# Per-tile transpose of x3 moved from the tensor engine to 32x32 vector-engine transposes through a new SBUF buffer, with the mix and the scalar-engine steps reordered

A Trainium2 kernel in raw Bass, reviewed for correctness before it was run.

## The reference

~~~python
import numpy as np
import jax
import jax.numpy as jnp
def _softmax(x, axis=-1):
    return jax.nn.softmax(x, axis=axis)
def _gelu(x):
    return jax.nn.gelu(x, approximate=True)
def _silu(x):
    return jax.nn.silu(x)
def _sigmoid(x):
    return jax.nn.sigmoid(x)
def _layernorm(x, axis=-1, eps=1e-05):
    m = jnp.mean(x, axis=axis, keepdims=True)
    v = jnp.var(x, axis=axis, keepdims=True)
    return (x - m) / jnp.sqrt(v + eps)
def _scatter_add(tgt, idx, src, axis=0):
    return tgt.at[idx].add(src)
def _segment_sum(src, seg, n):
    return jax.ops.segment_sum(src, seg, n)
kernel_name = 'mk_cond_resid_d4_seqx_r8_130fcc'
def setup_inputs(seed: int=0):
    np.random.seed(seed)
    _w = jnp.asarray
    def _rec_inputs():
        import jax
        import jax.numpy as jnp
        _rk = jax.random.key(seed)
        x = -0.0003929 + 0.9999 * jax.random.normal(jax.random.fold_in(_rk, 1), (128, 32, 512), jnp.float32)
        _lenS = 32 - jax.random.randint(jax.random.fold_in(_rk, 7), (128,), 0, max(1, 32 // 4) + 1, jnp.int32)
        _lenS2 = 32 - jax.random.randint(jax.random.fold_in(_rk, 8), (128,), 0, max(1, 32 // 4) + 1, jnp.int32)
        itok_B_78_3631 = jax.random.randint(jax.random.fold_in(_rk, 11), (128,), 78, 454, jnp.int32)
        itok_B_0_15 = jax.random.randint(jax.random.fold_in(_rk, 12), (128,), 0, 16, jnp.int32)
        itok_B_2_6 = jax.random.randint(jax.random.fold_in(_rk, 13), (128,), 2, 7, jnp.int32)
        return (x, itok_B_78_3631, itok_B_0_15, itok_B_2_6)
    x, itok_B_78_3631, itok_B_0_15, itok_B_2_6 = _rec_inputs()
    def _L0_cond_setup():
        import math
        import jax, jax.numpy as jnp
        import numpy as np
        B, H, N, L = (16, 32, 64, 512)
        DT_MIN, DT_MAX = (0.001, 0.1)
        def _get_kernel(log_dt, C, log_A_real, A_imag, length):
            dt = jnp.exp(log_dt)
            Cc = C[..., 0] + 1j * C[..., 1]
            A = -jnp.exp(log_A_real) + 1j * A_imag
            dtA = A * dt[:, None]
            Ct = Cc * (jnp.exp(dtA) - 1.0) / A
            P = dtA[:, :, None] * jnp.arange(length, dtype=jnp.float32)
            K = 2.0 * jnp.einsum('hn,hnl->hl', Ct, jnp.exp(P)).real
            return K
        key = jax.random.key(seed)
        ks = jax.random.split(key, 5)
        u = jax.random.normal(ks[0], (B, H, L), dtype=jnp.float32)
        log_dt = jax.random.uniform(ks[1], (H,), dtype=jnp.float32) * (math.log(DT_MAX) - math.log(DT_MIN)) + math.log(DT_MIN)
        C = jax.random.normal(ks[2], (H, N, 2), dtype=jnp.float32)
        log_A_real = jnp.log(0.5 * jnp.ones((H, N), dtype=jnp.float32))
        A_imag = math.pi * jnp.broadcast_to(jnp.arange(N, dtype=jnp.float32), (H, N))
        D = jax.random.normal(ks[3], (H,), dtype=jnp.float32)
        length = jax.random.randint(ks[4], (B,), 1, L + 1, dtype=jnp.int32)
        return {'u': u, 'log_dt': log_dt, 'C': C, 'log_A_real': log_A_real, 'A_imag': A_imag, 'D': D, 'length': length}
    _L0_cond_all = _L0_cond_setup()
    _L0_cond_in = {k: v for k, v in _L0_cond_all.items() if k in ('log_dt', 'C', 'log_A_real', 'A_imag', 'D')}
    del _L0_cond_all
    def _L1_cond_setup():
        import jax, jax.numpy as jnp
        import numpy as np
        B, C, T = (64, 32, 512)
        S, D = (16, 32)
        key = jax.random.key(seed)
        k1, k2, k3 = jax.random.split(key, 3)
        x = jax.random.normal(k1, (B, C, T), dtype=jnp.float32)
        condition = jax.random.randint(k2, (B,), 0, S, dtype=jnp.int64)
        bound = float(np.sqrt(6.0 / C))
        weights = jax.random.uniform(k3, (S, C, D), dtype=jnp.float32, minval=-bound, maxval=bound)
        return {'x': x, 'condition': condition, 'weights': weights}
    _L1_cond_all = _L1_cond_setup()
    _L1_cond_in = {k: v for k, v in _L1_cond_all.items() if k in ('weights',)}
    del _L1_cond_all
    def _L2_cond_setup():
        import jax, jax.numpy as jnp
        import numpy as np
        NUM_CONDITIONS = 16
        IN_CH = 32
        OUT_CH = 32
        B = 64
        T = 512
        key = jax.random.key(seed)
        k_x, k_w, k_c = jax.random.split(key, 3)
        x = jax.random.normal(k_x, (B, IN_CH, T), dtype=jnp.float32)
        bound = float(np.sqrt(6.0 / IN_CH))
        weights = jax.random.uniform(k_w, (NUM_CONDITIONS, IN_CH, OUT_CH), dtype=jnp.float32, minval=-bound, maxval=bound)
        condition = jax.random.randint(k_c, (B,), 0, NUM_CONDITIONS, dtype=jnp.int64)
        return {'x': x, 'weights': weights, 'condition': condition}
    _L2_cond_all = _L2_cond_setup()
    _L2_cond_in = {k: v for k, v in _L2_cond_all.items() if k in ('weights',)}
    del _L2_cond_all
    def _L3_cond_setup():
        import jax, jax.numpy as jnp
        import numpy as np
        B, N, H, F = (4, 64, 512, 1376)
        L, R, RANK = (1, 16, 16)
        SCALE = 0.5
        key = jax.random.key(seed)
        ks = jax.random.split(key, 12)
        nrm = lambda k, shape, fan: jax.random.normal(k, shape, jnp.float32) * fan ** (-0.5)
        inp = {'x': jax.random.normal(ks[0], (B, N, H), jnp.float32), 'W_gate': nrm(ks[1], (F, H), H), 'W_up': nrm(ks[2], (F, H), H), 'W_down': nrm(ks[3], (H, F), F), 'A_gate': nrm(ks[4], (L, R, RANK, H), H), 'B_gate': nrm(ks[5], (L, R, F, RANK), RANK), 'A_up': nrm(ks[6], (L, R, RANK, H), H), 'B_up': nrm(ks[7], (L, R, F, RANK), RANK), 'A_down': nrm(ks[8], (L, R, RANK, F), F), 'B_down': nrm(ks[9], (L, R, H, RANK), RANK), 'lora_indices': jax.random.randint(ks[10], (B,), 0, R), 'layer_idx': 0}
        return inp
    _L3_cond_all = _L3_cond_setup()
    _L3_cond_in = {k: v for k, v in _L3_cond_all.items() if k in ('W_gate', 'W_up', 'W_down', 'A_gate', 'B_gate', 'A_up', 'B_up', 'A_down', 'B_down')}
    del _L3_cond_all
    return {'x': x, 'itok_B_78_3631': itok_B_78_3631, 'itok_B_0_15': itok_B_0_15, 'itok_B_2_6': itok_B_2_6, 'L0_cond_log_dt': _L0_cond_in['log_dt'], 'L0_cond_C': _L0_cond_in['C'], 'L0_cond_log_A_real': _L0_cond_in['log_A_real'], 'L0_cond_A_imag': _L0_cond_in['A_imag'], 'L0_cond_D': _L0_cond_in['D'], 'L1_cond_weights': _L1_cond_in['weights'], 'L2_cond_weights': _L2_cond_in['weights'], 'L3_cond_W_gate': _L3_cond_in['W_gate'], 'L3_cond_W_up': _L3_cond_in['W_up'], 'L3_cond_W_down': _L3_cond_in['W_down'], 'L3_cond_A_gate': _L3_cond_in['A_gate'], 'L3_cond_B_gate': _L3_cond_in['B_gate'], 'L3_cond_A_up': _L3_cond_in['A_up'], 'L3_cond_B_up': _L3_cond_in['B_up'], 'L3_cond_A_down': _L3_cond_in['A_down'], 'L3_cond_B_down': _L3_cond_in['B_down']}
def reference(x, itok_B_78_3631, itok_B_0_15, itok_B_2_6, L0_cond_log_dt, L0_cond_C, L0_cond_log_A_real, L0_cond_A_imag, L0_cond_D, L1_cond_weights, L2_cond_weights, L3_cond_W_gate, L3_cond_W_up, L3_cond_W_down, L3_cond_A_gate, L3_cond_B_gate, L3_cond_A_up, L3_cond_B_up, L3_cond_A_down, L3_cond_B_down):
    import jax
    import jax.numpy as jnp
    def _L0_cond_ref(u, log_dt, C, log_A_real, A_imag, D, length):
        import math
        import jax, jax.numpy as jnp
        import numpy as np
        B, H, N, L = (16, 32, 64, 512)
        DT_MIN, DT_MAX = (0.001, 0.1)
        def _get_kernel(log_dt, C, log_A_real, A_imag, length):
            dt = jnp.exp(log_dt)
            Cc = C[..., 0] + 1j * C[..., 1]
            A = -jnp.exp(log_A_real) + 1j * A_imag
            dtA = A * dt[:, None]
            Ct = Cc * (jnp.exp(dtA) - 1.0) / A
            P = dtA[:, :, None] * jnp.arange(length, dtype=jnp.float32)
            K = 2.0 * jnp.einsum('hn,hnl->hl', Ct, jnp.exp(P)).real
            return K
        Bq, Hq, Lq = u.shape
        K = _get_kernel(log_dt, C, log_A_real, A_imag, Lq)
        n = 2 * Lq
        kf = jnp.fft.rfft(K, n=n)
        uf = jnp.fft.rfft(u, n=n)
        y = jnp.fft.irfft(uf * kf[None], n=n)[..., :Lq]
        y = y + u * D[:, None]
        mask = (jnp.arange(Lq)[None, :] < length[:, None]).astype(u.dtype)
        return y * mask[:, None, :]
    def _L1_cond_ref(x, condition, weights):
        import jax, jax.numpy as jnp
        import numpy as np
        B, C, T = (64, 32, 512)
        S, D = (16, 32)
        W = weights[condition]
        return jnp.einsum('bct,bcd->bdt', x, W)
    def _L2_cond_ref(x, weights, condition):
        import jax, jax.numpy as jnp
        import numpy as np
        NUM_CONDITIONS = 16
        IN_CH = 32
        OUT_CH = 32
        B = 64
        T = 512
        W = weights[condition]
        return jnp.einsum('bct,bcd->bdt', x, W)
    def _L3_cond_ref(x, W_gate, W_up, W_down, A_gate, B_gate, A_up, B_up, A_down, B_down, lora_indices, layer_idx):
        import jax, jax.numpy as jnp
        import numpy as np
        B, N, H, F = (4, 64, 512, 1376)
        L, R, RANK = (1, 16, 16)
        SCALE = 0.5
        def lora_add(base, inp, A, B):
            Ab = A[layer_idx][lora_indices]
            Bb = B[layer_idx][lora_indices]
            t = jnp.einsum('bri,bni->bnr', Ab, inp)
            return base + jnp.einsum('bor,bnr->bno', Bb, t) * SCALE
        gate = lora_add(jnp.einsum('bnh,fh->bnf', x, W_gate), x, A_gate, B_gate)
        up = lora_add(jnp.einsum('bnh,fh->bnf', x, W_up), x, A_up, B_up)
        act = jax.nn.silu(gate) * up
        down = lora_add(jnp.einsum('bnf,hf->bnh', act, W_down), act, A_down, B_down)
        return down
    x = x + _L0_cond_ref(x, L0_cond_log_dt, L0_cond_C, L0_cond_log_A_real, L0_cond_A_imag, L0_cond_D, itok_B_78_3631)
    x = x + _L1_cond_ref(x, itok_B_0_15, L1_cond_weights)
    x = x + _L2_cond_ref(x, L2_cond_weights, itok_B_0_15)
    x = x + _L3_cond_ref(x, L3_cond_W_gate, L3_cond_W_up, L3_cond_W_down, L3_cond_A_gate, L3_cond_B_gate, L3_cond_A_up, L3_cond_B_up, L3_cond_A_down, L3_cond_B_down, itok_B_2_6, 0)
    return x
_drawn_inputs = setup_inputs
def setup_inputs(seed=0):
    import zlib
    import numpy as np
    out = dict(_drawn_inputs(seed))
    spreads = {'L0_cond_log_A_real': (-0.6931471824645996, 0.2)}
    factors = {}
    for name, (base, spread) in spreads.items():
        noise = np.random.default_rng([zlib.crc32(name.encode()), seed]).standard_normal(out[name].shape)
        drawn = base * np.exp(spread * noise) if base else spread * noise
        out[name] = jnp.asarray(drawn.astype(out[name].dtype))
    for name, factor in factors.items():
        out[name] = (out[name] * factor).astype(out[name].dtype)
    return out
~~~

## The kernel before

This version passed the check below.

Parts that the change does not touch are left out, as marked.

~~~python
import math
from contextlib import ExitStack
import concourse.bass as bass
from concourse import mybir
ALU = mybir.AluOpType
ACT = mybir.ActivationFunctionType
F32 = mybir.dt.float32
F32R = mybir.dt.float32r
I32 = mybir.dt.int32
SP, ACTE = mybir.EngineType.SP, mybir.EngineType.Activation
B, C, T = 128, 32, 512
NS = 64
NCOND = 16
F = 1376
NA, RANK = 16, 16
P = 128
KT = T // P
FT = -(-F // P)
FTAIL = F - (FT - 1) * P
FP = FT * P
UI, UN = 32, T // 32
GB = P // C
NG = 2
BB = NG * GB
TB = BB * C
NBLK = B // BB
WGU = 2 * KT * FP
TN = GB * C
NT = B // GB
PAIRS = ((8, 11), (0, 4), (4, 8))
FW = {q: min(b * P, F) - a * P for q, (a, b) in enumerate(PAIRS)}
NAG = 2 * GB * RANK
KW = 2 * F + NAG
OFF_U = F + NAG
NAD = GB * RANK
DW = NAD + T + NAD
DH = (NAD + T) // 2
WA, WAD, WB, WBD = RANK * 2 * KT, RANK * FT, FT * 2 * P, T
WDJ = ((0, 4), (4, 8), (8, 11))
NW = 2 * KT + len(WDJ)
ROUND = 12582912.0
PIC = 3.1415925
# ... lines 43 to 46 left out
K_ID, K_BLK = 0, 128
K_N = 384
K_T, K_PU, K_PV, K_S = 0, 512, 528, 560
K_PN = 568
NTP = 4
NUW = 6
NWE, NUE = 6, 10
NW_KF, NW_T, NW_MLP = 4, 40, 30
UCOLS, VCOLS = C * UN, C * UI
X_SB = UCOLS
X_SBH = UCOLS + C
X_V = UCOLS + 2 * C
X_COS = X_V + VCOLS
X_CB = X_COS + UCOLS
X_N = X_CB + C
def cond_resid_kernel(nc, xT, x, lens, idx, ssm, dskip, cst, cstp, w1t, w2, wall, ta, tad, tb, tbd, out):
    kpad = nc.dram_tensor("kpad", (C, P + T), F32, kind="Internal").ap()
    x1p = nc.dram_tensor("x1p", (B * C, T), F32, kind="Internal").ap()
    tm_d = nc.dram_tensor("tm_d", (NCOND, C, 2, C), F32, kind="Internal").ap()
    x1p_bct = x1p.rearrange("(b c) t -> b c t", c=C)
    ctx = ExitStack()
    with ctx:
        def sem(name):
            return ctx.enter_context(nc.semaphore(name))
        def sbin(stack):
            return lambda name, shape, dt=F32: stack.enter_context(nc.sbuf_tensor(name, shape, dt))
        ps = ctx.enter_context(nc.psum_tensor("ps", [P, 8, 512], F32))
        gub = [ps[:, n, :] for n in range(4)]
        atp = ps[:, 4, :]
        misc = ps[:, 5, :]
        acc = [ps[:, 6 + n, 0:DH] for n in range(2)]
        yp = [ps[:, n, :] for n in range(4)]
# ... lines 79 to 92 left out
        wbd = sb("wbd", [P, 2, 2, P], F32R)
        wg_hi, wg_raw, wg_lo = split_buffers("wg", [P, KT, KW])
        with ExitStack() as early:
            ua = sbin(early)("ua", [P, NUW, 2, KT * B])
        wd_hi = sbin(ctx)("wd_hi", [P, FT, DW], F32R)
        with ExitStack() as early:
            ub = sbin(early)("ub", [P, NUW, 2, KT * B])
        with ExitStack() as raw_only:
            wd_raw = sbin(raw_only)("wd_raw", [P, FT, DW])
# ... lines 102 to 111 left out
        brs = [sb("braw0", [P, 4 * 2 * P])]
        bdraw = sb("bdraw", [P, T])
        mask = sb("mask", [P, GB * RANK])
        agraw = sb("agraw", [P, GB * WA])
        adraw = sb("adraw", [P, GB * WAD])
        x1_hi, xa, x1_lo = split_buffers("x1", [P, T])
        x1s = [x1_hi, x1_lo]
        xb = sb("xb", [P, T])
        prep = ExitStack()
        sb = sbin(prep)
        csp = sb("csp", [P, K_PN])
        pk = sb("pk", [P, 5, C])
        dsk = sb("dsk", [1, C])
        xs = sb("xs", [P, X_N])
        kk = sb("kk", [P, X_N])
        ex = sb("ex", [P, C, UN + UI])
        sm = sb("sm", [P, 24, C])
        two_k = sb("two_k", [P, 2, C], I32)
        zer = sb("zer", [C, P])
        kf = sb("kf", [UN, C, UI])
        prep.close()
        conv = ExitStack()
        sb = sbin(conv)
        tr = sb("tr", [P, NTP, 2, T])
        yo = sb("yo", [P, 2, 2, T])
        ux = sb("ux", [P, C // 2 - 2 * NUW, 2, KT * B])
        conv.close()
        sb = sbin(ctx)
        brs.append(sb("braw1", [P, 4 * 2 * P]))
        bst = sb("bst", [P, 2, 4 * 2 * P], F32R)
        bdst = sb("bdst", [P, T], F32R)
        x3n = sb("x3n", [P, 2, T])
        x3s = [sb("x3_hi", [P, KT, TN], F32R), sb("x3_lo", [P, KT, TN], F32R)]
        act_t = sb("act_t", [P, T])
        ats = [sb("at_hi", [P, T], F32R), sb("at_lo", [P, T], F32R)]
        tm = sb("tm", [P, 2, P])
        ts2 = [sb("t_hi", [P, 2, P], F32R), sb("t_lo", [P, 2, P], F32R)]
        tr2 = sb("tr2", [P, 2, P])
        tdm = sb("tdm", [P, P])
        tdr = sb("tdr", [P, P])
        tds = [sb("td_hi", [P, P], F32R), sb("td_lo", [P, P], F32R)]
        outb = sb("outb", [P, T])
        names = """pk cst cstp small lens w12 zer kf kout wm wms tst tt0 tt1 tt2 tt3 x0
            a1 da dch ph tg kuv kps whi wlo wlv y
            ev yst0 yst1 wz msk
            xin xsum x1hi x1lo wbd x3mm x3n x3t x3hi x3lo
            ag aghi aglo ad adhi adlo b0 b1 bhi blo bd bdhi bdlo
            bfree la tm tmt thi2 tlo2 gu silu mul att ahi alo td tdm tdt tdhi tdlo accd evac ost""".split() + [
            f"wl{n}" for n in range(NW)] + [f"u{q}" for q in range(C // 2)]
        s = {n: sem("s_" + n) for n in names}
        def at(eng, value):
            return value if isinstance(value, int) else eng.snap(value)
        ident = cs[:, K_ID:K_ID + P]
        tvals = csp[:, K_T:K_T + T]
        def u_pair(q):
            return (ub[:, q] if q < NUW else ua[:, q - NUW] if q < 2 * NUW else ux[:, q - 2 * NUW])
        def load_toeplitz(eng, q):
            src = kpad[2 * q:2 * q + 2, 0:T]
            src = bass.AP(src.tensor, src.offset, [[1, P], [P + T, 2], [1, T]])
            eng.dma_start(tr[:, q % NTP], src).then_inc(s[f"tt{q % NTP}"], 16)
        def load_u(eng, q):
            eng.dma_start(u_pair(q), xT[2 * q:2 * q + 2].rearrange("c p w -> p c w")).then_inc(s[f"u{q}"], 16)
        def entries(engine, i, which, count, lo, hi):
            row = ixs[0:1, bass.ds((i * 2 + which) * BB + lo, hi - lo)]
            _, values = nc.values_load_multi_w_load_instructions(row, engines=(engine,), min_val=0, max_val=count - 1)
            return [bass.ds(v, 1) for v in values]
        pu = csp[:, K_PU:K_PU + UN]
# ... lines 179 to 183 left out
        def at_end(n):
            return x3s[n][:].rearrange("p k n -> p (k n)")
        def w_part(gate_up, down, n):
            if n < 2 * KT:
                u, k = n // KT, n % KT
                return gate_up[:, k, u * OFF_U:u * OFF_U + F]
            j0, j1 = WDJ[n - 2 * KT]
            return down[:, j0:j1, NAD:NAD + T]
        def w_hbm(n):
            if n < 2 * KT:
                return wall[:, n * FP:n * FP + F]
            j0, j1 = WDJ[n - 2 * KT]
            return wall[:, WGU + j0 * T:WGU + j1 * T].rearrange("p (j t) -> p j t", t=T)
        def ad_slot(tile, p):
# ... lines 198 to 202 left out
        def ag_from(u):
            return agraw[:].rearrange("p (b r u k) -> p u k b r", b=GB, u=2, k=KT)[:, u]
        def ad_view(tile, p):
            return ad_slot(tile, p).rearrange("p j (b r) -> p j b r", r=RANK)
# ... lines 207 to 216 left out
        def _(sp):
# ... lines 218 to 309 left out
            def alongside(q):
                if q < 2 * KT - NWE:
                    load_w(NWE + q)
                if 1 <= q <= C // 2 - NUE:
                    load_u(sp, NUE + q - 1)
                if q == NUW - 1:
                    for n in range(2 * KT, NW):
                        load_w(n)
                if q == NUW + 1:
# ... lines 319 to 414 left out
        def _(act):
            def w_high(chunks):
                for n in chunks:
                    act.wait_ge(s[f"wl{n}"], 16)
                    nc.scalar.activation(w_part(wg_hi, wd_hi, n), w_part(wg_raw, wd_raw, n), ACT.Copy
                                         ).then_inc(s["whi"], 1)
            act.wait_ge(s["zer"], 1)
            act.dma_start(kpad[:, 0:P - 1], zer[:, 0:P - 1]).then_inc(s["kout"], 16)
            act.wait_ge(s["da"], 1)
            nc.scalar.activation(sm[:, 4, :], sm[:, 2, :], ACT.Tanh, scale=0.5).then_inc(s["a1"], 1)
            act.wait_ge(s["cstp"], 16)
            for h in range(C):
                last = nc.scalar.activation(ex[:, h, :], csp[:, K_PU:K_PU + UN + UI], ACT.Exp, scale=sm[:, 2, h:h + 1])
            last.then_inc(s["a1"], 1)
            w_high((0,))
            act.wait_ge(s["ph"], 2)
            nc.scalar.activation(xs[:, X_COS:X_N], xs[:, X_COS:X_N], ACT.Sin, bias=csp[:, K_S + 4:K_S + 5], scale=-1.0)
            nc.scalar.activation(xs[:, 0:X_V], xs[:, 0:X_V], ACT.Sin).then_inc(s["tg"], 1)
            nc.scalar.activation(xs[:, X_V:X_COS], xs[:, X_V:X_COS], ACT.Sin, bias=csp[:, K_S + 3:K_S + 4]
                                 ).then_inc(s["tg"], 1)
            act.wait_ge(s["wm"], 1)
            wm3 = wmp.rearrange("c (s d) -> c s d", d=C)
            nc.scalar.activation(wms[:, :, 0, :].bitcast(F32R), wm3, ACT.Copy).then_inc(s["wms"], 1)
            w_high(range(1, NWE))
            act.wait_ge(s["kf"], 1)
            act.dma_start(kpad[:, P - 1:P - 1 + T].rearrange("h (i j) -> i h j", j=UI), kf[:]).then_inc(s["kout"], 16)
            w_high(range(NWE, 2 * KT))
            act.wait_ge(s["y"], 4 * NUW)
            w_high(range(8, NW))
            copy = nc.scalar.activation
            def x1_high(t):
                act.wait_ge(s["xsum"], t + 1)
                copy(x1_hi[:], xa[:], ACT.Copy).then_inc(s["x1hi"], 1)
            def x3_copy(t, p):
                act.wait_ge(s["x3mm"], t + 1)
                copy(x3n[:, p, :], misc, ACT.Copy).then_inc(s["x3n"], 1)
            def x3_high(t):
                act.wait_ge(s["x3t"], t + 1)
                copy(x3s[0][:].rearrange("p k n -> p (k n)"), misc, ACT.Copy).then_inc(s["x3hi"], 1)
            def ag_high(t, first=False):
                act.wait_ge(s["ag"], (t + 1) * 16 * GB)
                if not first:
                    act.wait_ge(s["la"], t)
                for u in range(2):
                    last = copy(ag_view(wg_hi, u), ag_from(u), ACT.Copy)
                last.then_inc(s["aghi"], 1)
            def ad_high(t, p, free=None):
                act.wait_ge(s["ad"], (t + 1) * 16 * GB)
                if free is not None:
                    act.wait_ge(s["td"], free)
                copy(ad_view(wd_hi, p), ad_from(), ACT.Copy).then_inc(s["adhi"], 1)
            def b_high(t, p, q, free=None):
                slot = (p + q) % 2
                act.wait_ge(s[f"b{slot}"], (t * 3 + q - slot) * 8 * GB + 16 * GB)
                if free is not None:
                    act.wait_ge(s["gu"], free)
                copy(b_view(p, q), b_from(p, q), ACT.Copy, scale=odd[:, 0:1]).then_inc(s["bhi"], 1)
            def bd_high(t, first=False):
                act.wait_ge(s["bd"], (t + 1) * 16 * GB)
                if not first:
                    act.wait_ge(s["accd"], t)
                copy(bdst[:], bdraw[:], ACT.Copy, scale=odd[:, 0:1]).then_inc(s["bdhi"], 1)
            def silu(t, p, q):
                w = FW[q]
                act.wait_ge(s["gu"], t * 3 + q + 1)
                copy(act_t[:, 0:w], gub[2 * ((p + q) % 2)][:, 0:w], ACT.Silu).then_inc(s["silu"], 1)
            def a_high(t, q, to=None):
                n = PAIRS[q][1] - PAIRS[q][0]
                act.wait_ge(s["att"], t * 3 + q + 1)
                copy((ats[0] if to is None else to)[:, 0:n * P], atp[:, 0:n * P], ACT.Copy).then_inc(s["ahi"], 1)
            def t_high(t):
                act.wait_ge(s["tmt"], t + 1)
                copy(ts2[0][:], tr2[:], ACT.Copy).then_inc(s["thi2"], 1)
            def td_high(t):
                act.wait_ge(s["tdt"], t + 1)
                copy(tds[0][:], tdr[:], ACT.Copy).then_inc(s["tdhi"], 1)
            ag_high(0, True)
            ad_high(0, 0)
            x1_high(0)
            act.wait_ge(s["y"], C)
            act.wait_ge(s["yst0"], 16 * C // 4)
            act.wait_ge(s["yst1"], 16 * C // 4)
            x3_copy(0, 0)
            x3_high(0)
            act.wait_ge(s["msk"], 1)
            b_high(0, 0, 0)
            def tile_act(t, p, first=False, last=False):
                if not first:
                    silu(t - 1, 1 - p, 2)
                    a_high(t - 1, 2)
                t_high(t)
                b_high(t, p, 1, None if first else t * 3)
                silu(t, p, 0)
                if not first:
                    td_high(t - 1)
                a_high(t, 0)
                if not last:
                    ag_high(t + 1)
                    x1_high(t + 1)
                b_high(t, p, 2, t * 3 + 1)
                silu(t, p, 1)
                bd_high(t, first)
                a_high(t, 1)
                if not last:
                    x3_copy(t + 1, 1 - p)
                    ad_high(t + 1, 1 - p, None if first else t)
                    b_high(t + 1, 1 - p, 0, t * 3 + 2)
                    x3_high(t + 1)
            tile_act(0, 0, first=True)
            tile_act(1, 1)
            with act.Fori(1, NBLK - 1) as i:
                tile_act(i * 2, 0)
                tile_act(i * 2 + 1, 1)
            tile_act(NT - 2, 0)
            tile_act(NT - 1, 1, last=True)
            silu(NT - 1, 1, 2)
            a_high(NT - 1, 2, at_end(0))
            td_high(NT - 1)
        @block.vector
        def _(dve):
            chain = [0]
            def link(ins):
                chain[0] += 1
                ins.then_inc(s["dch"], 1)
                dve.wait_ge(s["dch"], chain[0])
            V = nc.vector
            def w_low(n):
                dve.wait_ge(s["whi"], n + 1)
                V.tensor_tensor(w_part(wg_lo, wd_lo, n), w_part(wg_raw, wd_raw, n),
                                w_part(wg_hi, wd_hi, n).bitcast(F32), ALU.subtract).then_inc(s["wlv"], 1)
            def v(n):
                return sm[:, n, :]
            DT, EA, A_, BI, TH = 0, 1, 2, 3, 4
            aim, cr, ci = pk[:, 2, :], pk[:, 3, :], pk[:, 4, :]
            dve.wait_ge(s["pk"], 16)
            ek, er, eq, e0 = sm[:, 5:7, :], sm[:, 7:9, :], sm[:, 9:11, :], sm[:, 11:13, :]
            link(V.tensor_scalar(e0, pk[:, 0:2, :], 87.0, -87.0, ALU.min, ALU.max))
            link(V.tensor_scalar(ek, e0, 1.0 / math.log(2.0), ROUND, ALU.mult, ALU.add))
            link(V.tensor_scalar(ek, ek, -ROUND, None, ALU.add))
            link(V.scalar_tensor_tensor(out=er, in0=ek, scalar=-L1, in1=e0, op0=ALU.mult, op1=ALU.add))
            V.tensor_scalar(two_k[:], ek, 127.0, 2.0 ** 23, ALU.add, ALU.mult)
# ... lines 556 to 632 left out
                            v(QQ).unsqueeze(2).to_broadcast([P, C, UN]), ALU.mult)
            link(V.tensor_tensor(uc3, xs[:, X_COS:X_COS + UCOLS].rearrange("p (h n) -> p h n", n=UN),
                                 v(PP).unsqueeze(2).to_broadcast([P, C, UN]), ALU.mult))
            link(V.tensor_tensor(kk[:, 0:UCOLS], kk[:, UCOLS:2 * UCOLS], kk[:, 0:UCOLS], ALU.subtract))
            V.tensor_tensor(us3, us3, ex[:, :, 0:UN], ALU.mult).then_inc(s["kuv"], 1)
            dve.wait_ge(s["wms"], 1)
            V.tensor_tensor(wms[:, :, 1, :].bitcast(F32R), wmp.rearrange("c (s d) -> c s d", d=C),
                            wms[:, :, 0, :], ALU.subtract).then_inc(s["wms"], 1)
            for n in range(2):
                dve.wait_ge(s["kps"], n + 1)
                last = V.tensor_scalar(kf[:].rearrange("i h j -> i (h j)")[:, n * 512:(n + 1) * 512], kp[n], 2.0,
                                       None, ALU.mult)
            link(last)
            dve.wait_ge(s["small"], 32)
            d0 = kf[0:1, :, 0:1].rearrange("i h j -> i (h j)")
            V.tensor_tensor(d0, d0, dsk[:], ALU.add).then_inc(s["kf"], 1)
            link(V.tensor_scalar(atp[:, 2 * P:3 * P], ident, 0.0, None, ALU.mult))
            link(V.tensor_reduce(odd[:], ident.rearrange("p (n e) -> p n e", e=2)[:, :, 1:2], mybir.AxisListType.XY, ALU.add))
            link(V.tensor_reduce(mask4[:], ident.rearrange("p (b e) -> p b e", b=GB), mybir.AxisListType.X, ALU.add))
            V.tensor_scalar(mask[:].rearrange("p (b r) -> p b r", b=GB), mask4[:].unsqueeze(2).to_broadcast([P, GB, RANK]),
                            0.5, None, ALU.mult).then_inc(s["msk"], 1)
            dve.wait_ge(s["msk"], 1)
            for h in range(C):
                q = h // 2
                if h in (10, 12):
                    w_low(NWE + (h - 10) // 2)
                dve.wait_ge(s["y"], h + 1)
                if q >= 2:
                    dve.wait_ge(s[f"yst{q % 2}"], 16 * (q // 2))
                V.tensor_tensor(yo[:, q % 2, h % 2, :], yp[h % 4], mk[:], ALU.mult).then_inc(s["ev"], 1)
            tt = V.tensor_tensor
            def x3_low(t):
                dve.wait_ge(s["x3hi"], t + 1)
                tt(x3s[1][:].rearrange("p k n -> p (k n)"), misc, x3s[0][:].rearrange("p k n -> p (k n)").bitcast(F32),
                   ALU.subtract).then_inc(s["x3lo"], 1)
            def t_mask(t, p):
                dve.wait_ge(s["la"], t + 1)
                dup = [2, NAD, 2]
                tt(tm[:].rearrange("p u (n e) -> p u n e", e=2),
                   gub[2 * (p % 2)][:, FW[0]:FW[0] + NAG].rearrange("p (u n) -> p u n", u=2).unsqueeze(3).to_broadcast([P] + dup),
                   mask[:].unsqueeze(1).unsqueeze(3).to_broadcast([P] + dup), ALU.mult).then_inc(s["tm"], 1)
            def t_turn(t):
                dve.wait_ge(s["tm"], t + 1)
                V.transpose(tr2[:].rearrange("p u n -> p (u n)"), tm[:].rearrange("p u n -> p (u n)")
                            ).then_inc(s["tmt"], 1)
            def td_turn(t):
                dve.wait_ge(s["tdm"], t + 1)
                V.transpose(tdr[:], tdm[:]).then_inc(s["tdt"], 1)
            def t_low(t):
                dve.wait_ge(s["thi2"], t + 1)
                tt(ts2[1][:], tr2[:], ts2[0][:].bitcast(F32), ALU.subtract).then_inc(s["tlo2"], 1)
            def act_mul(t, p, q):
                w = FW[q]
                dve.wait_ge(s["silu"], t * 3 + q + 1)
                tt(act_t[:, 0:w], act_t[:, 0:w], gub[2 * ((p + q) % 2) + 1][:, 0:w], ALU.mult).then_inc(s["mul"], 1)
            def a_low(t, q, to=None):
                n = PAIRS[q][1] - PAIRS[q][0]
                hi, lo = to or ats
                dve.wait_ge(s["ahi"], t * 3 + q + 1)
                tt(lo[:, 0:n * P], atp[:, 0:n * P], hi[:, 0:n * P].bitcast(F32), ALU.subtract
                   ).then_inc(s["alo"], 1)
            def td_mask(t, p):
                dve.wait_ge(s["td"], t + 1)
                cols = acc[0][:, 0:NAD] if p == 0 else acc[1][:, DH - NAD:DH]
                dup = [NAD, 2]
                tt(tdm[:].rearrange("p (n e) -> p n e", e=2), cols.unsqueeze(2).to_broadcast([P] + dup),
                   mask[:].unsqueeze(2).to_broadcast([P] + dup), ALU.mult).then_inc(s["tdm"], 1)
            def td_low(t):
                dve.wait_ge(s["tdhi"], t + 1)
                tt(tds[1][:], tdr[:], tds[0][:].bitcast(F32), ALU.subtract).then_inc(s["tdlo"], 1)
            def out_sum(t, p, stored=None):
                dve.wait_ge(s["accd"], t + 1)
                if stored is not None:
                    dve.wait_ge(s["ost"], stored)
                cut = DH - NAD if p == 0 else DH
                left = acc[0][:, NAD:DH] if p == 0 else acc[0]
                right = acc[1] if p == 0 else acc[1][:, 0:DH - NAD]
                tt(outb[:, 0:cut], left, x3n[:, p, 0:cut], ALU.add)
                tt(outb[:, cut:T], right, x3n[:, p, cut:T], ALU.add).then_inc(s["evac"], 1)
            dve.wait_ge(s["x0"], 16 * (5 + GB))
            tt(xa[:], xa[:], xb[:], ALU.add).then_inc(s["xsum"], 1)
            dve.wait_ge(s["x1hi"], 1)
            tt(x1_lo[:], xa[:], x1_hi[:].bitcast(F32), ALU.subtract).then_inc(s["x1lo"], 1)
            x3_low(0)
            def tile_dve(t, p, first=False, second=False, last=False):
                if not first:
                    act_mul(t - 1, 1 - p, 2)
                t_mask(t, p)
                t_turn(t)
                if not first:
                    a_low(t - 1, 2)
                t_low(t)
                if not first:
                    td_mask(t - 1, 1 - p)
                    td_turn(t - 1)
                act_mul(t, p, 0)
                if not first:
                    td_low(t - 1)
                a_low(t, 0)
                if not first:
                    out_sum(t - 1, 1 - p, None if second else (t - 1) * 16)
                act_mul(t, p, 1)
                a_low(t, 1)
                if not last:
                    x3_low(t + 1)
            tile_dve(0, 0, first=True)
            tile_dve(1, 1, second=True)
            with dve.Fori(1, NBLK - 1) as i:
                tile_dve(i * 2, 0)
                tile_dve(i * 2 + 1, 1)
            tile_dve(NT - 2, 0)
            tile_dve(NT - 1, 1, last=True)
            act_mul(NT - 1, 1, 2)
            a_low(NT - 1, 2, (at_end(0), at_end(1)))
            td_mask(NT - 1, 1)
            td_turn(NT - 1)
            td_low(NT - 1)
            out_sum(NT - 1, 1, (NT - 1) * 16)
        @block.tensor
        def _(pe):
            mm = nc.tensor.matmul
            pe.wait_ge(s["w12"], 32)
            pe.wait_ge(s["cst"], 16)
            idc = cs[0:C, K_ID:K_ID + C]
            for c in range(NCOND):
                o = wmp[:, c * C:(c + 1) * C]
                mm(o, w1s[:, c, :], w2s[:, c, :], start=True, stop=False)
                mm(o, w1s[:, c, :], idc, start=False, stop=False)
                mm(o, idc, w2s[:, c, :], start=False, stop=False)
                last = mm(o, idc, idc, start=False, stop=True)
            last.then_inc(s["wm"], 1)
            pe.wait_ge(s["kuv"], 1)
            for h in range(C):
                n, o = h // (C // 2), h % (C // 2) * UI
                last = mm(kp[n][:, o:o + UI], kk[:, h * UN:(h + 1) * UN],
                          xs[:, X_V + h * UI:X_V + (h + 1) * UI], start=True, stop=True)
                if (h + 1) % (C // 2) == 0:
                    last.then_inc(s["kps"], 1)
            PASSES = ((0, 0), (0, 1), (1, 0))
            def keep_warm(bank, n):
                for _ in range(n):
                    mm(bank[:, 0:2 * P], wg_hi[:, 0, 0:P], wg_hi[:, 0, 0:2 * P], start=True, stop=True)
            pe.wait_ge(s["whi"], 1)
            pe.wait_ge(s["wms"], 2)
            keep_warm(misc, NW_KF)
            pe.wait_ge(s["kf"], 1)
            keep_warm(misc, NW_T)
            for h in range(C):
                q = h // 2
                if h % 2 == 0:
                    pe.wait_ge(s[f"u{q}"], 16)
                    pe.wait_ge(s[f"tt{q % NTP}"], 16 * (q // NTP) + 16)
                if h >= 4:
                    pe.wait_ge(s["ev"], h - 3)
                for c in range(KT):
                    last = mm(yp[h % 4][:, c * P:T], u_pair(q)[:, h % 2, c * P:(c + 1) * P],
                              tr[:, q % NTP, h % 2, 0:T - c * P], start=(c == 0), stop=(c == KT - 1))
                last.then_inc(s["y"], 1)
            wgs = [wg_hi, wg_lo]
            wds = [wd_hi, wd_lo]
            def mix(t, p):
                pe.wait_ge(s["x1hi"], t + 1)
                pe.wait_ge(s["wbd"], (t + 1) * 16 * GB)
                mm(misc, wbd[:, p, 0, :], x1_hi[:], start=True, stop=False)
                mm(misc, wbd[:, p, 1, :], x1_hi[:], start=False, stop=False)
                pe.wait_ge(s["x1lo"], t + 1)
                mm(misc, wbd[:, p, 0, :], x1_lo[:], start=False, stop=True).then_inc(s["x3mm"], 1)
            def x3_turn(t, p):
                pe.wait_ge(s["x3n"], t + 1)
                for k in range(KT):
                    last = nc.tensor.transpose(misc[:, k * P:(k + 1) * P], x3n[:, p, k * P:(k + 1) * P], ident)
                last.then_inc(s["x3t"], 1)
            def chunk(p, q, u):
                bank = gub[2 * ((p + q) % 2) + u]
                w = FW[q]
                o = u * OFF_U + PAIRS[q][0] * P
                n = w + NAG if (q == 0 and u == 0) else w
                for k in range(KT):
                    for a, b in PASSES:
                        last = mm(bank[:, 0:n], x3s[a][:, k, :], wgs[b][:, k, o:o + n],
                                  start=(k == 0 and a + b == 0), stop=False, skip_group_check=True)
                return last
            def lora_b(t, p, q):
                pe.wait_ge(s["blo"], t * 3 + q + 1)
                w = FW[q]
                n = (PAIRS[q][1] - PAIRS[q][0]) * P
                for u in range(2):
                    for a in range(2):
                        last = mm(gub[2 * ((p + q) % 2) + u][:, 0:w], ts2[a][:, u, :],
                                  bst[:, (p + q) % 2, u * n:u * n + w], start=False, stop=(a == 1),
                                  skip_group_check=True)
                last.then_inc(s["gu"], 1)
            def a_turn(t, q):
                pe.wait_ge(s["mul"], t * 3 + q + 1)
                j0, j1 = PAIRS[q]
                for j in range(j0, j1):
                    m = P if j < FT - 1 else FTAIL
                    o = (j - j0) * P
                    last = nc.tensor.transpose(atp[0:m, o:o + P], act_t[:, o:o + m], ident)
                last.then_inc(s["att"], 1)
            def down(t, p, q, blocks=None):
                pe.wait_ge(s["alo"], t * 3 + q + 1)
                j0, j1 = PAIRS[q]
                for j in range(j0, j1) if blocks is None else blocks:
                    m = P if j < FT - 1 else FTAIL
                    for a, b in PASSES:
                        for h in range(2):
                            o = NAD * p + h * DH
                            last = mm(acc[h], ats[a][0:m, (j - j0) * P:(j - j0 + 1) * P], wds[b][0:m, j, o:o + DH],
                                      start=(q == 0 and j == j0 and a + b == 0), stop=False, skip_group_check=True)
                if q == 2:
                    last.then_inc(s["td"], 1)
            def down_half(h, blocks):
                j0 = PAIRS[2][0]
                o = NAD + h * DH
                for j in blocks:
                    for a, b in PASSES:
                        last = mm(acc[h], at_end(a)[:, (j - j0) * P:(j - j0 + 1) * P], wds[b][:, j, o:o + DH],
                                  start=False, stop=False, skip_group_check=True)
                return last
            def lora_b_down(t, p):
                pe.wait_ge(s["tdlo"], t + 1)
                pe.wait_ge(s["bdlo"], t + 1)
                cut = DH - NAD if p == 0 else DH
                left = acc[0][:, NAD:DH] if p == 0 else acc[0]
                right = acc[1] if p == 0 else acc[1][:, 0:DH - NAD]
                for a in range(2):
                    mm(left, tds[a][:], bdst[:, 0:cut], start=False, stop=(a == 1), skip_group_check=True)
                    last = mm(right, tds[a][:], bdst[:, cut:T], start=False, stop=(a == 1), skip_group_check=True)
                last.then_inc(s["accd"], 1)
            keep_warm(atp, NW_MLP)
            mix(0, 0)
            keep_warm(atp, 4)
            x3_turn(0, 0)
            keep_warm(atp, 10)
            pe.wait_ge(s["ev"], C)
            pe.wait_ge(s["wlo"], 6)
            pe.wait_ge(s["wlv"], 2)
            def tile_pe(t, p, first=False, last=False):
                pe.wait_ge(s["x3lo"], t + 1)
                pe.wait_ge(s["aglo"], t + 1)
                chunk(p, 0, 0).then_inc(s["la"], 1)
                if not first:
                    a_turn(t - 1, 2)
                chunk(p, 0, 1)
                if not first:
                    down(t - 1, 1 - p, 2)
                pe.wait_ge(s["tlo2"], t + 1)
                lora_b(t, p, 0)
                chunk(p, 1, 0)
                a_turn(t, 0)
                chunk(p, 1, 1)
                if not first:
                    lora_b_down(t - 1, 1 - p)
                lora_b(t, p, 1)
                chunk(p, 2, 0)
                if not first:
                    pe.wait_ge(s["evac"], t)
                else:
                    pe.wait_ge(s["wlo"], 9)
                pe.wait_ge(s["adlo"], t + 1)
                down(t, p, 0)
                a_turn(t, 1)
                if not last:
                    mix(t + 1, 1 - p)
                chunk(p, 2, 1)
                lora_b(t, p, 2)
                if not last:
                    x3_turn(t + 1, 1 - p)
                    down(t, p, 1)
            tile_pe(0, 0, first=True)
            tile_pe(1, 1)
            with pe.Fori(1, NBLK - 1) as i:
                tile_pe(i * 2, 0)
                tile_pe(i * 2 + 1, 1)
            tile_pe(NT - 2, 0)
            tile_pe(NT - 1, 1, last=True)
            j0, j1 = PAIRS[1]
            down(NT - 1, 1, 1, range(j0, j0 + 2))
            a_turn(NT - 1, 2)
            down(NT - 1, 1, 1, range(j0 + 2, j1))
            pe.wait_ge(s["alo"], NT * 3)
            j0, j1 = PAIRS[2]
            down_half(1, range(j0, j1)).then_inc(s["td"], 1)
            down_half(0, range(j0, j0 + 2))
            down_half(0, range(j0 + 2, j1))
            lora_b_down(NT - 1, 1)
def kernel(**inputs):
    import numpy as np
    import concourse.bacc as bacc
    from concourse import mybir as mb
    from concourse.bass_utils import run_bass_kernel_spmd
    g = {k: np.ascontiguousarray(v) for k, v in inputs.items()}
    x = g["x"]
    xT = x.transpose(1, 2, 0).reshape(C, KT, P, B)[:, :, ::-1].transpose(0, 2, 1, 3).reshape(C, P, KT * B)
    def twice(a):
        return np.concatenate([a.T, a.T], axis=0)
    ssm = np.stack([np.broadcast_to(g["L0_cond_log_dt"], (P, C)), twice(g["L0_cond_log_A_real"]),
                    twice(g["L0_cond_A_imag"]), twice(g["L0_cond_C"][..., 0]), twice(g["L0_cond_C"][..., 1])], axis=1)
    cst = np.zeros((P, K_N), np.float32)
    cst[:, K_ID:K_ID + P] = np.eye(P)
    cst[:, K_BLK:K_BLK + TB] = 0.5 * np.kron(np.eye(BB), np.ones((RANK, C)))
# ... lines 935 to 945 left out
    def hidden(w):
        o = np.zeros((P, KT, FP), np.float32)
        o[:, :, :F] = w.T.reshape(KT, P, F).transpose(1, 0, 2)
        return o.reshape(P, KT * FP)
    wd = np.zeros((FP, T), np.float32)
    wd[:F] = g["L3_cond_W_down"].T
    wall = np.concatenate([hidden(g["L3_cond_W_gate"]), hidden(g["L3_cond_W_up"]),
                           wd.reshape(FT, P, T).transpose(1, 0, 2).reshape(P, FT * T)], axis=1)
    a2 = np.stack([g["L3_cond_A_gate"][0], g["L3_cond_A_up"][0]], axis=1)
    ta = a2.reshape(NA, 2, RANK, KT, P).transpose(0, 4, 2, 1, 3).reshape(NA, P, WA)
    ad = np.zeros((NA, RANK, FP), np.float32)
    ad[:, :, :F] = g["L3_cond_A_down"][0]
# ... lines 958 to 973 left out
    for name, a in arrays.items():
        a = np.ascontiguousarray(a)
        feeds["in_" + name] = a
        args.append(nc.dram_tensor("in_" + name, a.shape, mb.dt.from_np(a.dtype), kind="ExternalInput").ap())
    args.append(nc.dram_tensor("out_x", (B * C, T), mb.dt.from_np(np.dtype("float32")), kind="ExternalOutput").ap())
# ... lines 979 to 982 left out
~~~

## The change

The change takes the x3 transpose off the tensor engine. The vector engine now builds the transposed tile with sixteen blockwise transposes from `x3n` into a new SBUF buffer `x3r`, and the high/low split reads `x3r` instead of the PSUM bank `misc`. Because `misc` then carries only the mix result, `mix(t + 1, 1 - p)` moves ahead of the first down projection and `x3_copy` moves ahead of `a_high(t, 1)`. The next tile's x3 should be ready sooner, and the tensor engine is left with more room for matmuls.

~~~diff
--- before.py
+++ after.py
@@ -141,8 +141,9 @@
         bst = sb("bst", [P, 2, 4 * 2 * P], F32R)
         bdst = sb("bdst", [P, T], F32R)
         x3n = sb("x3n", [P, 2, T])
         x3s = [sb("x3_hi", [P, KT, TN], F32R), sb("x3_lo", [P, KT, TN], F32R)]
+        x3r = sb("x3r", [P, T])
         act_t = sb("act_t", [P, T])
         ats = [sb("at_hi", [P, T], F32R), sb("at_lo", [P, T], F32R)]
         tm = sb("tm", [P, 2, P])
         ts2 = [sb("t_hi", [P, 2, P], F32R), sb("t_lo", [P, 2, P], F32R)]
@@ -449,9 +450,9 @@
                 act.wait_ge(s["x3mm"], t + 1)
                 copy(x3n[:, p, :], misc, ACT.Copy).then_inc(s["x3n"], 1)
             def x3_high(t):
                 act.wait_ge(s["x3t"], t + 1)
-                copy(x3s[0][:].rearrange("p k n -> p (k n)"), misc, ACT.Copy).then_inc(s["x3hi"], 1)
+                copy(x3s[0][:].rearrange("p k n -> p (k n)"), x3r[:], ACT.Copy).then_inc(s["x3hi"], 1)
             def ag_high(t, first=False):
                 act.wait_ge(s["ag"], (t + 1) * 16 * GB)
                 if not first:
                     act.wait_ge(s["la"], t)
@@ -513,14 +514,15 @@
                     x1_high(t + 1)
                 b_high(t, p, 2, t * 3 + 1)
                 silu(t, p, 1)
                 bd_high(t, first)
+                if not last:
+                    x3_copy(t + 1, 1 - p)
                 a_high(t, 1)
                 if not last:
-                    x3_copy(t + 1, 1 - p)
                     ad_high(t + 1, 1 - p, None if first else t)
+                    x3_high(t + 1)
                     b_high(t + 1, 1 - p, 0, t * 3 + 2)
-                    x3_high(t + 1)
             tile_act(0, 0, first=True)
             tile_act(1, 1)
             with act.Fori(1, NBLK - 1) as i:
                 tile_act(i * 2, 0)
@@ -662,10 +664,18 @@
                 V.tensor_tensor(yo[:, q % 2, h % 2, :], yp[h % 4], mk[:], ALU.mult).then_inc(s["ev"], 1)
             tt = V.tensor_tensor
             def x3_low(t):
                 dve.wait_ge(s["x3hi"], t + 1)
-                tt(x3s[1][:].rearrange("p k n -> p (k n)"), misc, x3s[0][:].rearrange("p k n -> p (k n)").bitcast(F32),
+                tt(x3s[1][:].rearrange("p k n -> p (k n)"), x3r[:], x3s[0][:].rearrange("p k n -> p (k n)").bitcast(F32),
                    ALU.subtract).then_inc(s["x3lo"], 1)
+            def x3_turn(t, p):
+                dve.wait_ge(s["x3n"], t + 1)
+                for i in range(GB):
+                    for j in range(GB):
+                        part = x3n[i * C:(i + 1) * C, p, :].rearrange("n (k f) -> n k f", f=P)[:, :, j * C:(j + 1) * C]
+                        turned = x3r[j * C:(j + 1) * C, :].rearrange("f (k n) -> f k n", n=P)[:, :, i * C:(i + 1) * C]
+                        last = V.transpose(turned, part)
+                last.then_inc(s["x3t"], 1)
             def t_mask(t, p):
                 dve.wait_ge(s["la"], t + 1)
                 dup = [2, NAD, 2]
                 tt(tm[:].rearrange("p u (n e) -> p u n e", e=2),
@@ -712,8 +722,9 @@
             dve.wait_ge(s["x0"], 16 * (5 + GB))
             tt(xa[:], xa[:], xb[:], ALU.add).then_inc(s["xsum"], 1)
             dve.wait_ge(s["x1hi"], 1)
             tt(x1_lo[:], xa[:], x1_hi[:].bitcast(F32), ALU.subtract).then_inc(s["x1lo"], 1)
+            x3_turn(0, 0)
             x3_low(0)
             def tile_dve(t, p, first=False, second=False, last=False):
                 if not first:
                     act_mul(t - 1, 1 - p, 2)
@@ -731,8 +742,10 @@
                 a_low(t, 0)
                 if not first:
                     out_sum(t - 1, 1 - p, None if second else (t - 1) * 16)
                 act_mul(t, p, 1)
+                if not last:
+                    x3_turn(t + 1, 1 - p)
                 a_low(t, 1)
                 if not last:
                     x3_low(t + 1)
             tile_dve(0, 0, first=True)
@@ -796,13 +809,8 @@
                 mm(misc, wbd[:, p, 0, :], x1_hi[:], start=True, stop=False)
                 mm(misc, wbd[:, p, 1, :], x1_hi[:], start=False, stop=False)
                 pe.wait_ge(s["x1lo"], t + 1)
                 mm(misc, wbd[:, p, 0, :], x1_lo[:], start=False, stop=True).then_inc(s["x3mm"], 1)
-            def x3_turn(t, p):
-                pe.wait_ge(s["x3n"], t + 1)
-                for k in range(KT):
-                    last = nc.tensor.transpose(misc[:, k * P:(k + 1) * P], x3n[:, p, k * P:(k + 1) * P], ident)
-                last.then_inc(s["x3t"], 1)
             def chunk(p, q, u):
                 bank = gub[2 * ((p + q) % 2) + u]
                 w = FW[q]
                 o = u * OFF_U + PAIRS[q][0] * P
@@ -861,11 +869,9 @@
                     last = mm(right, tds[a][:], bdst[:, cut:T], start=False, stop=(a == 1), skip_group_check=True)
                 last.then_inc(s["accd"], 1)
             keep_warm(atp, NW_MLP)
             mix(0, 0)
-            keep_warm(atp, 4)
-            x3_turn(0, 0)
-            keep_warm(atp, 10)
+            keep_warm(atp, 24)
             pe.wait_ge(s["ev"], C)
             pe.wait_ge(s["wlo"], 6)
             pe.wait_ge(s["wlv"], 2)
             def tile_pe(t, p, first=False, last=False):
@@ -889,17 +895,16 @@
                 if not first:
                     pe.wait_ge(s["evac"], t)
                 else:
                     pe.wait_ge(s["wlo"], 9)
+                if not last:
+                    mix(t + 1, 1 - p)
                 pe.wait_ge(s["adlo"], t + 1)
                 down(t, p, 0)
                 a_turn(t, 1)
-                if not last:
-                    mix(t + 1, 1 - p)
                 chunk(p, 2, 1)
                 lora_b(t, p, 2)
                 if not last:
-                    x3_turn(t + 1, 1 - p)
                     down(t, p, 1)
             tile_pe(0, 0, first=True)
             tile_pe(1, 1)
             with pe.Fori(1, NBLK - 1) as i:
~~~

## The check

The check is the build for the chip, then a run in the instruction-level simulator with its race detector on. The run must end, and the outputs must be finite and agree with the reference within bounds. The ways it can end:

A. it passes
B. a data race: two accesses to the same memory (SBUF, PSUM or DRAM) that nothing orders, a PSUM bank conflict among them
C. a semaphore race: a wait that different increments can meet, or an increment or clear that is not ordered with a wait and can change what the wait sees
D. deadlock or hang: instructions wait on each other for ever, whether the build finds the cycle, the simulator stops, or the run times out
E. NaN or inf turns up in an output or on the way
F. wrong values: finite, but they differ from the reference by more than the check allows
G. a read of memory that was never written or still holds another tile's data, or an access out of bounds
H. the build refuses the kernel: no space, an operand or instruction that the hardware rules do not allow, or a check of the builder such as low-precision accumulation
I. the chip stops the program with an error

## The review, before the run

**Layout of the turn.** For each (i, j), `part` is [32, 4, 32] from partitions 32i, and `turned` is [32, 4, 32] at partitions 32j. Blockwise this gives `x3r[32j+f, 128k+32i+n] = x3n[32i+n, 128k+32j+f]`, the same matrix that the four PE transposes left in `misc`. The remaining doubt is whether the builder takes a 3-D pattern here. The older calls flatten to two dimensions, but those tiles were contiguous anyway.

**SBUF space and aliasing.** The late buffers grow from 36864 to 38912 bytes per partition. That is below the 40960 bytes of `tr`, `yo` and `ux`, which share the region, so the peak does not rise. `x3r` lands on the last 2 KiB of `yo`. Its first write waits for `x3n`, which the scalar engine raises only after `y >= C` and both `yst` waits (128 = 8 stores of 16). The buffers shifted behind it are first written still later. Safe.

**`misc`.** It is written by `mix(t+1)` and read by `x3_copy(t+1)`, ordered by `x3mm`. The next mix comes after `pe.wait_ge(s["x3lo"], t + 1)` of the next tile, and x3lo follows x3hi, x3t and x3n. Safe.

**`x3n`.** `x3_copy(t+1, 1-p)` overwrites the half that `out_sum(t-1)` reads. The moved mix still stands after `pe.wait_ge(s["evac"], t)`. Safe.

**`x3r`.** `x3_high(t)` and `x3_low(t)` read it. `x3_turn(t+1)` rewrites it only after a chain that starts at x3lo(t) and runs through the PE and `x3n`. Safe.

**Counts and deadlock.** x3mm, x3n, x3t, x3hi and x3lo each rise once per tile, as before. `x3_turn(t+1)` on the vector engine needs `mix(t+1)`, which needs evac(t-1), x1hi and x1lo. None of these that is visible waits on work behind the turn. The `x1lo` producer is in omitted lines, but mix moves only past the `adlo` wait, `down(t,p,0)` and `a_turn(t,1)`. No cycle found.

**`x3s`, the place deserving least trust.** `x3_hi` and `x3_lo` are single buffers. Each chunk of tile t reads them as the stationary operand: `mm(bank[:, 0:n], x3s[a][:, k, :], ...)`. The last reader is `chunk(p, 2, 1)`.

Before the change, `x3_turn(t+1)` ran on the PE behind `chunk(p, 2, 1)`. The wait `act.wait_ge(s["x3t"], t + 1)` therefore also proved that the chunk had finished, and it protected the overwrite of `x3s`.

Now x3t comes from the vector engine. Its chain is x3t(t+1) <- x3n <- x3mm <- `mix(t+1)`, and the mix is issued before `chunk(p, 2, 1)`. So x3t says nothing about that chunk.

The other waits ahead of `x3_high(t+1)` on the scalar engine do not help:
- `silu(t,p,1)` waits for gu >= 3t+2, which is `lora_b(t,p,1)`, before the chunk.
- `a_high(t,1)` waits for att >= 3t+2, which is `a_turn(t,1)`, just before the chunk.
- `ad_high` waits for td >= t at most, from the previous tile.
- `b_high(t+1, ..., 0)` waits for the count of its own load and for gu >= 3t+2, and it now follows `x3_high` anyway.

Only gu >= 3t+3, raised by `lora_b(t,p,2)`, would cover `chunk(p, 2, 1)`. The scalar engine first waits for it in the next tile's `silu(t, p, 2)`.

On the vector engine, `act_mul(t,p,1)`, `x3_turn` and `a_low(t,1)` also depend on nothing later than `a_turn(t,1)`. `x3_low(t+1)` thus has the same hole for `x3s[1]`.

Take t = 0. The PE finishes `a_turn(0,1)` and starts twelve matmuls of 352 columns reading `x3s`. Meanwhile the scalar engine may do `a_high(0,1)`, `ad_high(1)` and then overwrite `x3_hi`. The sixteen vector transposes may delay the write past the reads in practice, but no semaphore orders them. A detector that goes by ordering reports this on the first tile, and it recurs on every tile except the last.

**Numerics.** The turn and the copies are exact before the split, so a schedule that happened to be lucky would give the same values.

Chances: A 0.10, B 0.72, C 0.01, D 0.03, E 0.01, F 0.03, G 0.01, H 0.08, I 0.01.

Forecast: B.

## The result

The version failed with a data race.

~~~text
RaceCondition: Single-core race (core 0)
WRITE(x3_hi) without proper synchronization with prior op READ(x3_hi) which is PE instruction #423, but this WRITE is only synchronized with PE instructions through #421.
Prior Instruction I-3307 :  PE Matmult out=[dt.float32@ps_set+512:[[4096, 128], [1, 512]]] in=[dt.float32r@wg_lo_set+2016:[[11520, 128], [1, 512]], dt.float32r@x3_hi_set:[[512, 128], [1, 128]]] start_tensor_calc=False stop_tensor_calc=False tile_size=(128, 128) tile_position=(0, 0) 
Current Instruction I-1977 : ACT Activation wait:S[s_x3t]>=2 out=[dt.float32r@x3_hi_set:[[512, 128], [1, 512]]] in=[dt.float32@x3r_set:[[512, 128], [1, 512]], 0, 1, 0] func=ActivationFunctionType.Copy  update:S[s_x3hi]++1
~~~

## The repair

A later version passed the same check. Against the failing version:

~~~diff
--- before.py
+++ after.py
@@ -443,20 +443,22 @@
             act.wait_ge(s["y"], 4 * NUW)
             w_high(range(8, NW))
             copy = nc.scalar.activation
             def x1_high(t):
                 act.wait_ge(s["xsum"], t + 1)
                 copy(x1_hi[:], xa[:], ACT.Copy).then_inc(s["x1hi"], 1)
             def x3_copy(t, p):
                 act.wait_ge(s["x3mm"], t + 1)
                 copy(x3n[:, p, :], misc, ACT.Copy).then_inc(s["x3n"], 1)
-            def x3_high(t):
+            def x3_high(t, free=None):
                 act.wait_ge(s["x3t"], t + 1)
+                if free is not None:
+                    act.wait_ge(s["gu"], free)
                 copy(x3s[0][:].rearrange("p k n -> p (k n)"), x3r[:], ACT.Copy).then_inc(s["x3hi"], 1)
             def ag_high(t, first=False):
                 act.wait_ge(s["ag"], (t + 1) * 16 * GB)
                 if not first:
                     act.wait_ge(s["la"], t)
                 for u in range(2):
                     last = copy(ag_view(wg_hi, u), ag_from(u), ACT.Copy)
                 last.then_inc(s["aghi"], 1)
             def ad_high(t, p, free=None):
@@ -514,20 +516,20 @@
                     x1_high(t + 1)
                 b_high(t, p, 2, t * 3 + 1)
                 silu(t, p, 1)
                 bd_high(t, first)
                 if not last:
                     x3_copy(t + 1, 1 - p)
                 a_high(t, 1)
                 if not last:
                     ad_high(t + 1, 1 - p, None if first else t)
-                    x3_high(t + 1)
                     b_high(t + 1, 1 - p, 0, t * 3 + 2)
+                    x3_high(t + 1, t * 3 + 3)
             tile_act(0, 0, first=True)
             tile_act(1, 1)
             with act.Fori(1, NBLK - 1) as i:
                 tile_act(i * 2, 0)
                 tile_act(i * 2 + 1, 1)
             tile_act(NT - 2, 0)
             tile_act(NT - 1, 1, last=True)
             silu(NT - 1, 1, 2)
             a_high(NT - 1, 2, at_end(0))
~~~

## Which parts matter

Each of these was run through the same check:

- only the part of the repair at lines 452 to 454 (from `def x3_high(t):`) of the failing version: failed with a data race, as before

## Why

**The fault.** `x3s` holds one high and one low buffer. Every chunk of tile t reads them in `mm(bank[:, 0:n], x3s[a][:, k, :], wgs[b][:, k, o:o + n],`. The scalar engine overwrites `x3s[0]` for tile t+1 in `x3_high`, whose only own wait was `act.wait_ge(s["x3t"], t + 1)`.

In the passing version `x3_turn(t + 1, 1 - p)` ran on the PE after `chunk(p, 2, 1)` and `lora_b(t, p, 2)`. `x3t` therefore also proved that tile t's last read of `x3s` was over. After the change the vector engine raises `x3t`. Its chain is `x3n`, then `x3mm`, then `mix(t + 1, 1 - p)`. That mix stands before `chunk(p, 2, 1)`, as it already did in the passing version, so with the turn off the PE the proof is gone.

**The message, decoded.** The write waits for `S[s_x3t]>=2`, so it is `x3_high(1)`, called from `tile_act(0, 0, first=True)`.

The read uses `wg_lo` at 2016. `NAG` is 128 and `OFF_U` is 1376 + 128 = 1504. With u = 1 and q = 2 the offset is 1504 + 4·128 = 2016. The output at `ps_set+512` is bank 1, so (p + q) % 2 is 0 and p is 0. The read is thus in tile 0's `chunk(p, 2, 1)`, at k = 0 and pass (0, 1).

The latest PE point that the scalar engine knew came from `a_high(0, 1)`, which waits for `att` at 2, raised by the last transpose of `a_turn(0, 1)`. The chunk follows directly in PE order. If each call is one instruction, that transpose is #421, the (0, 0) matmul is #422 and the (0, 1) matmul is #423. This fits "only synchronized with PE instructions through #421", though the numbering itself is inferred. Why the detector names #423 and not #422, which reads the same columns, is not shown.

**What the repair does.** `x3_high` gains `free`, and the call becomes `x3_high(t + 1, t * 3 + 3)`. `lora_b` raises `gu` once per q, three times per tile, so `gu` reaches 3t + 3 only at the end of `lora_b(t, p, 2)`. That call stands after `chunk(p, 2, 1)`. The Trainium skill (TensorE: Matmul & The Clock Gate) states that matmuls start and complete in program order, so the wait covers every read of `x3s` by tile t.

`x3_low(t + 1)` waits for `x3hi`, which now comes after that wait. This closes the same hole for `x3_lo`, which the run had not reported. The repair is a cure and not a silencing: it puts a true order between the reads and the write.

**Which lines matter.** The definition alone (`free=None` and its guarded wait) failed as before, because no caller passed a value. The added argument makes the wait real.

Moving `x3_high` behind `b_high(t + 1, 1 - p, 0, t * 3 + 2)` does not cure by itself, by the lines shown. Besides the count of its own load, whose issue is in omitted lines, that `b_high` waits for `gu` at 3t + 2, raised by `lora_b(t, p, 1)`, which is before the chunk. The move looks like a matter of timing: `b_high` need not stand behind the longer `gu` wait. Neither the move alone nor the new argument without the move was run. `x3_high(0)` passes nothing and needs nothing, since no tile has read `x3s` yet.

## On a chip

It could do harm on a chip: if the scalar engine got there first, the rest of tile 0's `chunk(p, 2, 1)` would load tile 1's x3 as its stationary operand and give wrong up-projection values. The Trainium skill (Trainium Architecture — The Big Picture) says that engines run in parallel and order themselves only through semaphores, and calls unsynchronised access to the same memory a real hazard. Whether the timing would ever lose this race was not run.

## The review in hindsight

The review was right on the letter, the buffer, the reader and the writer. The deciding step was to ask what `x3t` had proved besides its own data: "The wait `act.wait_ge(s["x3t"], t + 1)` therefore also proved that the chunk had finished". It then went through most of the other waits around `x3_high(t+1)` on the scalar engine, leaving out among others `bd_high(t, first)`, whose `accd` wait concerns the previous tile, and found none past `a_turn(t,1)`, which fits the "through #421" in the message. It also named `gu >= 3t+3` as the count that would cover the chunk, which is the value the repair waits for.

One number is wrong: "twelve matmuls of 352 columns". With `PAIRS = ((8, 11), (0, 4), (4, 8))`, 352 is `FW[0]`; `FW[2]` is min(1024, 1376) − 512 = 512, as the matmul in the message shows. The unprotected reads therefore last longer than the review said, and the slip does not touch the ordering argument.

## What to carry to other kernels

When a step moves to another engine, list what its semaphore proved by program order on the old engine, beyond the data it announces. For each single-buffered operand that a waiter on that semaphore overwrites, find the last reader and check for a wait on a count that is raised by the completion of that reader or of an instruction that completes after it. Moving a producer earlier in one engine's order can weaken the waits that rest on it in the same way, though here the mix already stood ahead of `chunk(p, 2, 1)`. A guard parameter that defaults to no wait changes nothing until a caller passes a value, as the partial run showed.
